# A change to a kernel

A Trainium2 kernel in raw Bass. Each change is traced through the code before it is run; then its result is given, and at the end why.

## The inputs

The reference program's inputs, by name, type and shape:

~~~text
x: float32 [16, 256, 512]
ctx_2048: float32 [16, 256, 512]
L0_attn_qkv_w: float32 [3072, 512]
L0_attn_qkv_b: float32 [3072]
L0_attn_out_w: float32 [512, 2048]
L0_attn_out_b: float32 [512]
L0_attn_sinks: float32 [32]
L0_xattn_ssm_kernel: float32 [32, 512]
L0_xattn_D: float32 [32]
L0_ffn_factors: float32 [8, 512, 512]
L0_ffn_bias: float32 [512]
~~~

## The kernel

This version passes the check below. Parts that the changes do not touch are left out, as marked.

~~~python
import math
from contextlib import ExitStack
import numpy as np
import concourse.bass as bass
from concourse import mybir
F32 = mybir.dt.float32
F32R = mybir.dt.float32r
ALU = mybir.AluOpType
ACT = mybir.ActivationFunctionType
AX = mybir.AxisListType
P = 128
B, T, D = 16, 256, 512
NT = T // P
KD = D // P
HD = 64
NKV, QM = 8, 4
NH = NKV * QM
GS = NKV // 2
GW = (QM + 2) * HD
# ... lines 20 to 22 left out
CHUNK = 2 * (QM + 2) * HD
EPS = 1e-5
SK = P + T
# ... lines 26 to 30 left out
NY = BG * NPAIR
# ... lines 32 to 50 left out
    before = np.where(k <= q, MASKED, 0.0)
# ... lines 52 to 57 left out
def attention_part(nc, x, wqkv, bqkv, wout, bout, sinks, rope, masks, ident, factors, ssm_pad, dcoef,
# ... lines 59 to 62 left out
    with ExitStack() as ctx:
        def sb(name, shape, dt=F32):
            return ctx.enter_context(nc.sbuf_tensor(name, shape, dt))
        def ps(name):
            return ctx.enter_context(nc.psum_tensor(name, [P, 512], F32))
        def sem(name):
            return ctx.enter_context(nc.semaphore(name))
        wh = sb("wh", [P, GS, KD, GW], F32R)
        wl = sb("wl", [P, GS, KD, GW], F32R)
        woh = sb("woh", [P, GS, 2, D], F32R)
        wol = sb("wol", [P, GS, 2, D], F32R)
        bias_sb = sb("bias_sb", [P, GS, GW])
        bo_sb = sb("bo_sb", [P, D])
        sink_sb = sb("sink_sb", [P, NH])
        rope_sb = sb("rope_sb", [P, NT, 2, HD])
        mask_sb = sb("mask_sb", [P, SK])
# ... lines 79 to 86 stand in the diff
        rstd = sb("rstd", [P, NT])
        mhalf = sb("mhalf", [P, NT])
        qk = sb("qk", [P, 2, QM + 1, HD])
        m1 = sb("m1", [P, 2, QM + 1, HD])
# ... lines 91 to 97 stand in the diff
        sk = sb("sk", [P, 4, 2 * NT])
        es = sb("es", [P, 4, 2 * NT])
        pT = sb("pT", [P, 2, 2, SK])
        den = sb("den", [P, 2 * NT])
        rden = sb("rden", [P, 2 * NT])
        o_sb = sb("o_sb", [P, 2, NT, QM, HD])
        oTh = sb("oTh", [P, 2, NT, 2, P], F32R)
        oTl = sb("oTl", [P, 2, NT, 2, P], F32R)
        xb = sb("xb", [P, NT, D])
        x1 = sb("x1", [P, NT, D])
        work = sb("work", [P, 3 * CHUNK])
# ... lines 109 to 112 left out
        ve2 = sb("ve2", [P, NT])
        rs2 = sb("rs2", [P, NT])
        tap0 = sb("tap0", [CH, 2])
        wP = ps("wP")
        tP = ps("tP")
        sP = [ps("sP0"), ps("sP1")]
        pP = ps("pP")
        vP = ps("vP")
        oP = [ps("oP0"), ps("oP1")]
# ... lines 122 to 126 left out
        hi_done = sem("hi_done")
# ... lines 128 to 135 left out
        x_landed = sem("x_landed")
# ... lines 137 to 140 left out
        ve_ready = sem("ve_ready")
        rstd_ready = sem("rstd_ready")
        xn_ready = sem("xn_ready")
        xt_done = sem("xt_done")
        xt_hi = sem("xt_hi")
        xt_lo = sem("xt_lo")
# ... lines 147 to 157 stand in the diff
        sk_ready = sem("sk_ready")
# ... lines 159 to 166 stand in the diff
        o_ready = sem("o_ready")
        ot_done = sem("ot_done")
        ot_hi = sem("ot_hi")
        ot_lo = sem("ot_lo")
        out_done = sem("out_done")
        xb_ready = sem("xb_ready")
        x1_ready = sem("x1_ready")
        ln2_chain = sem("ln2_chain")
        ve2_ready = sem("ve2_ready")
        rs2_ready = sem("rs2_ready")
        x1n_ready = sem("x1n_ready")
        x1t_done = sem("x1t_done")
        x1t_evac = sem("x1t_evac")
# ... lines 180 to 183 left out
        NM, HM = 2 * B // 2, B // 2
        def chunks(gs):
            return [("qkv", g, i) for g in gs for i in range(2)] + [("out", g, i) for g in gs for i in range(2)]
        first_chunks, second_chunks = chunks(range(GS)), chunks(range(GS, NKV))
        NF = len(first_chunks)
        def raw_of(c):
            kind, g, i = c
            if kind == "qkv":
                return wqkv[:, i * 2:i * 2 + 2, g, :], 2 * GW
            return wout[:, 2 * g + i, :], D
        def placed(c, w, wo):
            kind, g, i = c
# ... lines 196 to 201 stand in the diff
            eng.wait_ge(s, value)
        class Body:
            def __init__(self, m, sweep, number=None):
                self.m, self.sweep, self.number = m, sweep, number
                self.first = number == 0
                self.drain = number == NM
                self.joint = number == HM
            def here(self, p, lag):
                n = p - lag
                return not (self.first and n < 0) and not (self.drain and n >= 0)
            def old_sweep(self):
                return 0 if self.joint else self.sweep
        def bodies(eng, body):
            body(Body(0, 0, 0))
            body(Body(1, 0, 1))
            with eng.Fori(2, HM - 1) as m:
                body(Body(m, 0))
            body(Body(HM - 1, 0, HM - 1))
            body(Body(HM, 1, HM))
            body(Body(HM + 1, 1, HM + 1))
            with eng.Fori(HM + 2, NM - 1) as m:
# ... lines 223 to 228 stand in the diff
        def _(sp):
            sp.dma_start(x_in[:], rows(x, 0)).then_inc(x_landed, 16)
            sp.dma_start(id_sb[:], ident).then_inc(id_in, 16)
            def load_raw(n, c):
                src, width = raw_of(c)
                dst = work[:, (n % 3) * CHUNK:(n % 3) * CHUNK + width]
                if c[0] == "qkv":
                    dst = dst.rearrange("p (c n) -> p c n", c=2)
                sp.dma_start(dst, src).then_inc(raw_in[n % 3], 16)
            for n, c in enumerate(first_chunks):
                if n == 2:
                    sp.dma_start(bias_sb[:].rearrange("p g n -> p (g n)"), bqkv[0:GS * GW].partition_broadcast(P)).then_inc(c_in, 16)
                    sp.dma_start(rope_sb[:].rearrange("p t a d -> p t (a d)"), rope).then_inc(c_in, 16)
                if n == 4:
# ... lines 243 to 248 stand in the diff
            sp.dma_start(tap0[:, 0:1], ssm_pad[:, P - 1:P], allow_slow_non_contiguous=True).then_inc(tap_in, 16)
            sp.dma_start(tap0[:, 1:2], dcoef).then_inc(tap_in, 16)
            sp.dma_start(pad_dram, ssm_pad).then_inc(tap_in, 16)
            sp.dma_start(xb[:], rows(x, 0)).then_inc(xb_landed, 16)
            def split_loads(n):
                sp.wait_ge(lo_done, NF + n)
                load_raw(3 * (NF + n), second_chunks[n])
            def split_stores(n):
                kind, g, i = second_chunks[n]
                width = raw_of(second_chunks[n])[1]
                dst = (wq_dram if kind == "qkv" else wo_dram)[g - GS]
                sp.wait_ge(hi_done, NF + n + 1)
                sp.wait_ge(lo_done, NF + n + 1)
                for part in range(2):
                    sp.dma_start(dst[part][:, i * width:(i + 1) * width],
                                 work[:, (part + 1) * CHUNK:(part + 1) * CHUNK + width]).then_inc(spill, 16)
# ... lines 265 to 282 stand in the diff
                        b = 0
                    if not (y.drain or y.number == NM - 1 and a == 1):
                        sp.wait_ge(xn_ready, 4 * m + 2 * a + 2)
                        sp.dma_start(x_in[:], rows(x, b)).then_inc(x_landed, 16)
                    b = 2 * m - 2 + a - B * y.old_sweep()
                    sp.wait_ge(x1_ready, 4 * m - 2 + 2 * a)
                    sp.dma_start(rows(x1_dram if y.old_sweep() else part_dram, b), x1[:]).then_inc(x1_stored, 16)
                    if not (y.drain and a == 1):
                        nb = b + 1
                        late = y.old_sweep() == 1
                        if y.joint and a == 1:
                            nb, late = 0, True
                        if late:
                            sp.wait_ge(x1_stored, 16 * (2 * m - B + a))
                        sp.dma_start(xb[:], rows(part_dram if late else x, nb)).then_inc(xb_landed, 16)
                    if y.old_sweep():
                        sp.wait_ge(x1t_evac, 4 * m - 2 + 2 * a - 2 * B)
                        sp.dma_start(q2_dram[b], x1T).then_inc(x1t_stored, 16)
            bodies(sp, body)
            sp.wait_ge(x1_stored, 16 * 2 * B)
            sp.wait_ge(x1t_stored, 16 * B)
            sp.wait_ge(tap_out, 16)
# ... lines 305 to 319 stand in the diff
                last.then_inc(xt_done, 1)
            def qkv(y, p, j):
                h = 16 * y.m + 2 * p + j
# ... lines 323 to 332 stand in the diff
                wait(pe, qk_ready, h)
                wait(pe, v_ready, h)
# ... lines 335 to 358 stand in the diff
                last.then_inc(qt_done, 1)
# ... lines 360 to 381 stand in the diff
            def pv(y, u, j):
# ... lines 383 to 390 stand in the diff
                for a in range(2):
                    o = vP[:, a * P * 2:a * P * 2 + HD + 1]
                    pe.matmul(o, pT[:, s, a, 0:P], vu[:, 0, :], start=True, stop=True)
                    o = vP[:, a * P * 2 + P:a * P * 2 + P + HD + 1]
                    pe.matmul(o, pT[:, s, a, P:2 * P], vu[:, 0, :], start=True, stop=False)
                    last = pe.matmul(o, pT[:, s, a, 2 * P:3 * P], vu[:, 1, :], start=False, stop=True)
                last.then_inc(pv_done, 1)
# ... lines 398 to 408 stand in the diff
                                            o_sb[:, p % 2, t, 2 * c:2 * c + 2, :].rearrange("p a d -> p (a d)"), id_sb[:])
                last.then_inc(ot_done, 1)
# ... lines 411 to 424 stand in the diff
                    pe.wait_ge(wo_in[g], 32)
                if g == 0:
                    wait(pe, x1_ready, 4 * y.m + 2 * ((p - 5) // 4) - 1 + j)
                steps = [(oTh, woh), (oTl, woh), (oTh, wol)]
                for c in range(2):
                    for n, (a, w) in enumerate(steps):
                        last = pe.matmul(oP[j][:], a[:, (p - 5) % 2, j, c, :], w[:, g, c, :],
                                         start=(g == 0 and c == 0 and n == 0), stop=(g == GS - 1 and c == 1 and n == 2))
# ... lines 433 to 475 stand in the diff
            def split_high(n, src, dst):
                act.copy(dst, src).then_inc(hi_done, 1)
            def second_high(n):
                width = raw_of(second_chunks[n])[1]
                act.wait_ge(raw_in[0], 16 * ((NF + 2) // 3 + n + 1))
                wait(act, spill, 32 * n)
                if n == 0:
                    act.wait_ge(lo_done, NF)
                split_high(n, work[:, 0:width], work[:, CHUNK:CHUNK + width].bitcast(F32R))
            def reload(g):
                act.wait_ge(qkv_done, 16 * (HM - 1) + 2 * (4 + g) + 2)
                act.wait_ge(v_ready, 16 * (HM - 1) + 2 * (4 + g) + 2)
                act.wait_ge(spill, 32 * len(second_chunks))
                act.dma_start(wh[:, g].rearrange("p c n -> p (c n)").bitcast(F32), wq_dram[g, 0]).then_inc(w_in[g], 16)
                act.dma_start(wl[:, g].rearrange("p c n -> p (c n)").bitcast(F32), wq_dram[g, 1]).then_inc(w_in[g], 16)
                act.dma_start(bias_sb[:, g], bqkv[(GS + g) * GW:(GS + g + 1) * GW].partition_broadcast(P)).then_inc(w_in[g], 16)
            def reload_out(g):
# ... lines 493 to 508 stand in the diff
                act.wait_ge(nm_ready, h + 1)
                for a in range(2):
                    for t in range(NT):
                        cols = slice(t * P, P + 2 * t * P)
                        last = act.activation(pr[:, s, a, cols], pr[:, s, a, cols], ACT.Exp,
                                              bias=nm[:, s, 2 * a + t:2 * a + t + 1], scale=SM_SCALE)
                    last.then_inc(exp_done, 1)
# ... lines 516 to 526 stand in the diff
                wait(act, out_done, 2 * u - 2)
                act.copy(oTh[:, p % 2].rearrange("p t c n -> p (t c n)"), tP[:, 0:512]).then_inc(ot_hi, 1)
            def x1_evac(y, p, j):
                n = 4 * y.m - 4 + 2 * (p // 4) - 2 * B + j
# ... lines 531 to 559 stand in the diff
                        reload(3)
                    if y.joint and 2 <= p < 6:
                        reload_out(p - 2)
            bodies(act, body)
        @block.gpsimd
        def _(pool):
            pool.memset(mhalf[:], -0.5).then_inc(mhalf_set, 1)
            pool.memset(vv[:, :, :, HD:HD + 1], 1.0).then_inc(ones_set, 1)
            pool.wait_ge(mhalf_set, 1)
# ... lines 569 to 596 stand in the diff
                            last = pool.tensor_tensor(xb[:, t, :], xb[:, t, :], bo_sb[:], ALU.add)
                        last.then_inc(xb_ready, 1)
                    if y.first:
                        if p > 0:
                            pool.wait_ge(f_in, 16 * p)
                            pool.dma_start(fsum[:], factors[p], accum_op=ALU.add, max_dma_last_dim=4 * D).then_inc(f_in, 16)
                        else:
                            pool.dma_start(fsum[:], factors[0]).then_inc(f_in, 16)
                    if y.first and p == 7:
# ... lines 606 to 610 left out
        def _(dve):
            def layernorm_start(src, st, mvv, ve, chain, n, ready):
                for t in range(NT):
                    last = dve.bn_stats(st[:, t, :], src[:, t, :])
                last.then_inc(chain, 1)
                wait_apart(dve, passed, (chain, n + 1))
                for t in range(NT):
                    last = dve.bn_aggr(mvv[:, t, :], st[:, t, :])
                last.then_inc(chain, 1)
                dve.wait_ge(chain, n + 2)
                dve.tensor_scalar(ve[:], mvv[:, :, 1], EPS, None, ALU.add).then_inc(ready, 1)
            def layernorm_end(dst, src, mvv, rs, done):
                for t in range(NT):
                    dve.tensor_scalar(dst[:, t, :], src[:, t, :], mvv[:, t, 0:1], rs[:, t:t + 1],
                                      ALU.subtract, ALU.mult).then_inc(done, 1)
            def ln1_start(v):
                dve.wait_ge(x_landed, 16 * v + 16)
                layernorm_start(x_in, stats, mv, veps, ln_chain, 2 * v, ve_ready)
            def ln1_end(v):
# ... lines 630 to 641 stand in the diff
                wait(dve, out_done, 2 * u - 2)
                dve.tensor_tensor(oTl[:, p % 2].rearrange("p t c n -> p (t c n)"), tP[:, 0:512],
                                  oTh[:, p % 2].rearrange("p t c n -> p (t c n)").bitcast(F32), ALU.subtract).then_inc(ot_lo, 1)
            def qkv_evac(y, p, j):
# ... lines 646 to 677 stand in the diff
                wait_apart(dve, passed, (mask_landed, 16), (s_done, h + 1), (pt_done, 2 * (h - 3)), (es_ready, h - 3))
                for a in range(2):
                    for t in range(NT):
                        cols = slice(t * P, P + 2 * t * P)
                        last = dve.tensor_tensor_reduce(pr[:, s, a, cols], sP[a][:, cols], mask_sb[:, cols], 1.0, -3.0e38,
                                                        ALU.add, ALU.max, mx[:, s, 2 * a + t:2 * a + t + 1])
                last.then_inc(masked, 1)
                dve.wait_ge(masked, h + 1)
                dve.tensor_scalar(nm[:, s, :], mx[:, s, :], -SM_SCALE, None, ALU.mult).then_inc(nm_ready, 1)
# ... lines 687 to 691 left out
            def normalise(y, u, j):
# ... lines 693 to 697 left out
                dve.tensor_tensor(den[:].unsqueeze(2), v4[:, :, HD:HD + 1], es[:, s, :].unsqueeze(2), ALU.add).then_inc(den_ready, 1)
# ... lines 699 to 702 left out
                    wait(dve, ot_done, 8 * y.m + u - 1)
                dve.tensor_tensor(o_sb[:, u % 2, :, 2 * j:2 * j + 2, :].rearrange("p t a d -> p a t d"),
# ... lines 705 to 722 stand in the diff
                v = 2 * y.m - 2 + a - B
                dve.wait_ge(rs2_ready, v + 1)
                wait(dve, x1t_done, 2 * v)
                layernorm_end(x1n, x1, mv2, rs2, x1n_ready)
# ... lines 727 to 739 stand in the diff
                width = raw_of(second_chunks[n])[1]
                dve.wait_ge(hi_done, NF + n + 1)
                dve.tensor_tensor(work[:, 2 * CHUNK:2 * CHUNK + width].bitcast(F32R), work[:, 0:width],
                                  work[:, CHUNK:CHUNK + width], ALU.subtract).then_inc(lo_done, 1)
# ... lines 744 to 778 stand in the diff
        def sb(name, shape):
            return ctx.enter_context(nc.sbuf_tensor(name, shape, F32))
        def sem(name):
            return ctx.enter_context(nc.semaphore(name))
        kk = sb("kk", [P, 2, KD, 12, BG])
        tap = sb("tap", [P, 2, D])
        kv = sb("kv", [P, 2, KD, NY])
        qs = sb("qs", [P, 2, KD, 12, BG])
# ... lines 787 to 809 left out
        def wait(eng, s, value):
            if isinstance(value, int) and value <= 0:
                return
            eng.wait_ge(s, value)
# ... lines 814 to 825 left out
        def _(pool):
            def body(u, h, bg, s):
# ... lines 828 to 830 left out
                k0 = kk[:, s, :, 0:8, :].rearrange("p c i b -> p c (i b)")
# ... lines 832 to 866 left out
        def _(pe):
            def body(u, h, bg, s):
# ... lines 869 to 871 left out
                for d in range(KD):
                    for c in range(d, KD):
                        last = pe.matmul(y[:, s, c, 0:NY], tap[:, s, d * P:(d + 1) * P], kv[:, s, c - d, :],
# ... lines 875 to 904 left out
def mix_part(nc, x1_dram, big, bias, ident, fsum, out):
    NV = B * NT
    with ExitStack() as ctx:
        def sb(name, shape):
            return ctx.enter_context(nc.sbuf_tensor(name, shape, F32))
        def sem(name):
            return ctx.enter_context(nc.semaphore(name))
# ... lines 912 to 946 left out
        def wait(eng, s, value):
            if isinstance(value, int) and value <= 0:
                return
            eng.wait_ge(s, value)
# ... lines 951 to 975 left out
        def _(act):
# ... lines 977 to 983 left out
            rows = out.rearrange("b (t p) d -> (b t) p d", p=P)
# ... lines 985 to 1007 left out
        def _(pe):
            pe.wait_ge(const_in, 32)
            def body(v, w):
                t, m = w % 2, w // 2
                if has(v, 0):
                    pe.wait_ge(staged[m], 4 * (v - w) + 16)
                    wait(pe, x2_ready, v - 1)
                    for c in range(KD):
                        last = pe.transpose(aP[t][:, c * P:(c + 1) * P], stage[:, m, c, t * P:(t + 1) * P], id3[:])
# ... lines 1017 to 1057 left out
def decoder_layer(nc, x, ctxt, wqkv, bqkv, wout, bout, sinks, ssm_pad, dcoef, factors, bias, rope, masks, ident, out):
# ... lines 1059 to 1061 left out
    with nc.sbuf_tensor("fsum", [P, KD, D], F32) as fsum:
# ... lines 1063 to 1104 left out
~~~

## The check

Each version is built for the chip and then run in the instruction-level simulator with its race detector on. The run must end, and the outputs must be finite and agree with the reference within bounds. A version can fail by a data race, a semaphore race, a deadlock, NaN or inf, wrong values, a read of memory that it has not written, or a refusal by the build. The simulator fills memory that was never written with NaN and refuses most reads of bytes that still belong to an earlier tile.

## Change 1, to the kernel above

~~~diff
--- before.py
+++ after.py
@@ -79,8 +79,8 @@
         id_sb = sb("id_sb", [P, P])
         x_in = sb("x_in", [P, NT, D])
         xn = sb("xn", [P, NT, D])
-        xTh = sb("xTh", [P, NT, KD, P], F32R)
-        xTl = sb("xTl", [P, NT, KD, P], F32R)
+        xTh = sb("xTh", [P, 2, NT, KD, P], F32R)
+        xTl = sb("xTl", [P, 2, NT, KD, P], F32R)
         stats = sb("stats", [P, NT, 6])
         mv = sb("mv", [P, NT, 2])
         veps = sb("veps", [P, NT])
@@ -91,7 +91,8 @@
         m2 = sb("m2", [P, 2, QM + 1, HD])
         qr = sb("qr", [P, 2, QM + 2, HD])
         vv = sb("vv", [P, NKV, NT, HD + 1])
-        qT = sb("qT", [P, 2, 3, T])
+        qTh = sb("qTh", [P, 2, 3, T], F32R)
+        qTl = sb("qTl", [P, 2, 3, T], F32R)
         pr = sb("pr", [P, 4, 2, SK])
         mx = sb("mx", [P, 4, 2 * NT])
         nm = sb("nm", [P, 4, 2 * NT])
@@ -147,11 +148,11 @@
         qkv_done = sem("qkv_done")
         qk_ready = sem("qk_ready")
         v_ready = sem("v_ready")
-        m1_ready = sem("m1_ready")
-        m2_ready = sem("m2_ready")
+        m_ready = sem("m_ready")
         qr_ready = sem("qr_ready")
         qt_done = sem("qt_done")
-        qt_evac = sem("qt_evac")
+        qt_hi = sem("qt_hi")
+        qt_lo = sem("qt_lo")
         s_done = sem("s_done")
         masked = sem("masked")
         nm_ready = sem("nm_ready")
@@ -159,8 +160,7 @@
         exp_done = sem("exp_done")
         es_ready = sem("es_ready")
         pt_done = sem("pt_done")
-        pt_evac0 = sem("pt_evac0")
-        pt_evac1 = sem("pt_evac1")
+        pt_evac = sem("pt_evac")
         pv_done = sem("pv_done")
         den_ready = sem("den_ready")
         rden_ready = sem("rden_ready")
@@ -196,6 +196,13 @@
             if kind == "qkv":
                 return w[:, g % GS, i * 2:i * 2 + 2, :].rearrange("p c n -> p (c n)")
             return wo[:, g % GS, i, :]
+        FIRST_PEELED = 4
+        def first_of(k):
+            return range(min(FIRST_PEELED + 2 * k, NF), min(FIRST_PEELED + 2 * k + 2, NF))
+        def second_step(n):
+            return divmod((NF - FIRST_PEELED) // 2 + n, 16)
+        def second_of(number, k):
+            return [n for n in range(len(second_chunks)) if second_step(n) == (number, k)]
         def wait(eng, s, value):
             if isinstance(value, int) and value <= 0:
                 return
@@ -223,6 +230,8 @@
                 body(Body(m, 1))
             body(Body(NM - 1, 1, NM - 1))
             body(Body(NM, 1, NM))
+        def x_next(y, p, j):
+            return p % 4 in (1, 2) and j == 0 and not (y.drain or y.number == NM - 1 and p >= 4)
         def rows(a, b):
             return a[b].rearrange("(t p) d -> p t d", p=P)
         @block.sync
@@ -243,6 +252,9 @@
                     sp.dma_start(mask_sb[:], masks).then_inc(mask_landed, 16)
                     sp.dma_start(sink_sb[:], sinks.partition_broadcast(P)).then_inc(c_in, 16)
                     sp.dma_start(bo_sb[:], bout.partition_broadcast(P)).then_inc(c_in, 16)
+                if n == 6:
+                    sp.wait_ge(xn_ready, 2)
+                    sp.dma_start(x_in[:], rows(x, 1)).then_inc(x_landed, 16)
                 if n >= 3:
                     sp.wait_ge(lo_done, n - 2)
                 load_raw(n, c)
@@ -265,18 +277,18 @@
             def body(y):
                 m = y.m
                 if y.first:
-                    sp.wait_ge(xn_ready, 2)
-                    sp.dma_start(x_in[:], rows(x, 1)).then_inc(x_landed, 16)
-                    for n in range(len(second_chunks)):
+                    sp.wait_ge(xn_ready, 4)
+                    sp.dma_start(x_in[:], rows(x, 2)).then_inc(x_landed, 16)
+                for n in range(len(second_chunks)):
+                    if y.number == second_step(n)[0]:
                         split_loads(n)
                         split_stores(n)
-                        if n == 9:
-                            sp.wait_ge(xn_ready, 4)
-                            sp.dma_start(x_in[:], rows(x, 2)).then_inc(x_landed, 16)
+                if y.first:
+                    return
+                if y.number == 1:
                     sp.wait_ge(tap_added, 1)
                     sp.wait_ge(tap_in, 48)
                     sp.dma_start(pad_dram[:, P - 1:P], tap0[:, 0:1], allow_slow_non_contiguous=True).then_inc(tap_out, 16)
-                    return
                 for a in range(2):
                     b = 2 * m + a + 1 - B * y.sweep
                     if y.number == HM - 1 and a == 1:
@@ -305,15 +317,37 @@
         @block.tensor
         def _(pe):
             pe.wait_ge(id_in, 16)
-            def x_transposes(y, p, j):
-                v = 2 * y.m + p // 4
-                wait(pe, qt_evac, 16 * y.m + 2 * p - 2 + j)
-                if j == 0:
-                    wait(pe, ot_hi, 8 * y.m + p - 4)
-                    wait(pe, ot_lo, 8 * y.m + p - 4)
-                if y.first and p == 0 and j == 1:
-                    pe.wait_ge(xt_hi, 1)
-                    pe.wait_ge(xt_lo, 1)
+            def tp_free(y, p, j, slot):
+                w = 2 * y.m + p // 4
+                r = p % 4
+                last = slot == "last"
+                q_uses = 16 * NM if y.drain and p > 0 else 16 * y.m + 2 * (p - 1) + j + last
+                o_uses = 8 * NM if y.drain and p >= 4 else 8 * y.m + p - 4
+                x_uses = 2 * (w + 1) + [0, not (j == 0), 1 + (j == 1), 2][r]
+                if r == 1 and j == 0 or r == 2 and j == 0:
+                    x_uses = 2 * (w + 1) + r - 1
+                if y.number in (NM - 1, NM):
+                    x_uses = 4 * B if y.drain or p >= 4 else x_uses
+                x1_uses = 2 * (w - 2 - B) + (0 if r < 3 or j == 0 else 1 if slot == "first" else 2)
+                if y.first or y.drain or y.joint or y.number == NM - 1:
+                    wait(pe, qt_lo, q_uses)
+                    wait(pe, ot_lo, o_uses)
+                    wait(pe, xt_lo, x_uses)
+                    if y.old_sweep():
+                        wait(pe, x1t_evac, x1_uses)
+                elif slot == "last":
+                    pe.wait_ge(qt_lo, q_uses)
+                elif slot == "first":
+                    pe.wait_ge(x1t_evac, x1_uses)
+                elif j == 0:
+                    pe.wait_ge(ot_lo, o_uses)
+                elif r in (1, 2):
+                    pe.wait_ge(xt_lo, x_uses)
+                elif r == 3 and y.old_sweep():
+                    pe.wait_ge(x1t_evac, x1_uses)
+                else:
+                    pe.wait_ge(qt_lo, q_uses)
+            def x_transposes(v, j):
                 pe.wait_ge(xn_ready, 2 * v + j + 1)
                 for c in range(KD):
                     last = pe.transpose(tP[:, c * P:(c + 1) * P], xn[:, j, c * P:(c + 1) * P], id_sb[:])
@@ -323,10 +357,8 @@
                 v = 2 * y.m + p // 4
                 g = p % GS
                 if p % 4 == 0:
-                    pe.wait_ge(xt_hi, 2 * v + j + 1)
                     pe.wait_ge(xt_lo, 2 * v + j + 1)
                 if y.first and p < GS:
-                    pe.wait_ge(hi_done, 2 * p + 2)
                     pe.wait_ge(lo_done, 2 * p + 2)
                 if y.joint and p < GS:
                     pe.wait_ge(w_in[p], 48)
@@ -335,24 +367,13 @@
                 steps = [(xTh, wh), (xTl, wh), (xTh, wl)]
                 for c in range(KD):
                     for n, (a, w) in enumerate(steps):
-                        last = pe.matmul(wP[:, 0:GW], a[:, j, c, :], w[:, g, c, :],
+                        last = pe.matmul(wP[:, 0:GW], a[:, p // 4, j, c, :], w[:, g, c, :],
                                          start=(c == 0 and n == 0), stop=(c == KD - 1 and n == 2))
                 last.then_inc(qkv_done, 1)
             def q_transposes(y, p, j):
                 h = 16 * y.m + 2 * (p - 1) + j
                 pe.wait_ge(qr_ready, h + 1)
-                wait(pe, qt_evac, h)
-                if p % 4 == 0 and not y.drain:
-                    pe.wait_ge(xt_hi, 4 * y.m + p // 2 + j + 1)
-                    pe.wait_ge(xt_lo, 4 * y.m + p // 2 + j + 1)
-                if j == 0:
-                    wait(pe, ot_hi, 8 * y.m + p - 4)
-                    wait(pe, ot_lo, 8 * y.m + p - 4)
-                if y.old_sweep():
-                    if p % 4 == 3 and j == 0:
-                        pe.wait_ge(x1t_evac, 4 * y.m - 2 * B - 2 + 2 * (p // 4))
-                    if p % 4 == 2 and j == 1:
-                        pe.wait_ge(x1t_evac, 4 * y.m - 2 * B - 3 + 2 * (p // 4))
+                tp_free(y, p, j, "middle")
                 for c in range(3):
                     last = pe.transpose(tP[:, c * P:(c + 1) * P],
                                         qr[:, j, 2 * c:2 * c + 2, :].rearrange("p a d -> p (a d)"), id_sb[:])
@@ -360,22 +381,20 @@
             def scores(y, p, j):
                 h = 16 * y.m + 2 * (p - 2) + j
                 s = p % 2
-                pe.wait_ge(qt_evac, h - j + 2)
+                pe.wait_ge(qt_lo, h - j + 2)
                 wait(pe, masked, h)
                 for t in range(NT):
                     for a in range(2):
                         r = slice(a * HD, a * HD + HD)
                         k0 = t * P
-                        last = pe.matmul(sP[a][:, k0:P + 2 * k0], qT[r, s, j, t * P:(t + 1) * P],
-                                         qT[r, s, 2, 0:(t + 1) * P], start=True, stop=True)
+                        for n, (q, k) in enumerate([(qTh, qTh), (qTl, qTh), (qTh, qTl)]):
+                            last = pe.matmul(sP[a][:, k0:P + 2 * k0], q[r, s, j, t * P:(t + 1) * P],
+                                             k[r, s, 2, 0:(t + 1) * P], start=(n == 0), stop=(n == 2))
                 last.then_inc(s_done, 1)
             def p_transposes(y, p, j, a):
                 h = 16 * y.m + 2 * (p - 3) + j
                 pe.wait_ge(exp_done, 2 * h + a + 1)
-                if a == 0:
-                    wait(pe, pt_evac1, h)
-                else:
-                    pe.wait_ge(pt_evac0, h + 1)
+                wait(pe, pt_evac, 2 * h + a)
                 for c in range(3):
                     last = pe.transpose(pP[:, c * P:(c + 1) * P], pr[:, (2 * p + 2 + j) % 4, a, c * P:(c + 1) * P], id_sb[:])
                 last.then_inc(pt_done, 1)
@@ -383,8 +402,7 @@
                 h = 16 * y.m + 2 * u + j
                 s = j % 2
                 vu = vv[:, u % NKV]
-                pe.wait_ge(pt_evac0, h + 1)
-                pe.wait_ge(pt_evac1, h + 1)
+                pe.wait_ge(pt_evac, 2 * h + 2)
                 pe.wait_ge(v_ready, h - j + 2)
                 pe.wait_ge(ones_set, 1)
                 wait(pe, o_ready, h)
@@ -398,11 +416,7 @@
             def o_transposes(y, p):
                 u = 8 * y.m + p - 4
                 pe.wait_ge(o_ready, 2 * u + 2)
-                pe.wait_ge(qt_evac, 16 * NM if y.drain else 2 * u + 8)
-                wait(pe, ot_hi, u)
-                wait(pe, ot_lo, u)
-                if y.drain and p == 3:
-                    pe.wait_ge(x1t_evac, 4 * y.m - 2 * B - 2)
+                tp_free(y, p, 1, "last")
                 for t in range(NT):
                     for c in range(2):
                         last = pe.transpose(tP[:, (2 * t + c) * P:(2 * t + c + 1) * P],
@@ -411,14 +425,11 @@
             def out_projection(y, p, j):
                 u = 8 * y.m + p - 5
                 g = (p - 5) % GS
-                pe.wait_ge(ot_hi, u + 1)
                 pe.wait_ge(ot_lo, u + 1)
                 if y.first:
                     pe.wait_ge(lo_done, 2 * GS + 2 * (p - 5) + 2)
-                    pe.wait_ge(hi_done, 2 * GS + 2 * (p - 5) + 2)
                 if y.number == 1 and p == 0:
                     pe.wait_ge(lo_done, NF)
-                    pe.wait_ge(hi_done, NF)
                 if y.joint and p >= 5:
                     pe.wait_ge(wo_in[g], 32)
                 if y.number == HM + 1 and p == 0:
@@ -433,43 +444,40 @@
                 last.then_inc(out_done, 1)
             def x1_transposes(y, p, j):
                 pe.wait_ge(x1n_ready, 4 * y.m - 4 + 2 * (p // 4) - 2 * B + j + 1)
-                u = 8 * NM if y.drain and p >= 4 else 8 * y.m + p - 4 + j
-                if not y.drain:
-                    pe.wait_ge(qt_evac, 16 * y.m + 2 * p - 1 + j)
-                pe.wait_ge(ot_hi, u)
-                pe.wait_ge(ot_lo, u)
-                if j == 1:
-                    pe.wait_ge(x1t_evac, 4 * y.m - 4 + 2 * (p // 4) - 2 * B + 1)
+                tp_free(y, p, j, "first" if j else "last")
                 for c in range(KD):
                     last = pe.transpose(tP[:, c * P:(c + 1) * P], x1n[:, j, c * P:(c + 1) * P], id_sb[:])
                 last.then_inc(x1t_done, 1)
+            x_transposes(0, 0)
+            pe.wait_ge(xt_lo, 1)
+            x_transposes(0, 1)
             def body(y):
                 for p in range(8):
                     for j in range(2):
-                        fresh = p % 4 == 0 and not y.drain
-                        if fresh:
-                            x_transposes(y, p, j)
                         if y.here(p, 3):
                             p_transposes(y, p, j, 0)
-                        if not fresh and not y.drain:
+                        if not y.drain:
                             qkv(y, p, j)
+                        if p % 4 == 3 and j == 1 and y.old_sweep():
+                            x1_transposes(y, p, j)
                         if y.here(p, 3):
                             p_transposes(y, p, j, 1)
                         if y.here(p, 1):
                             q_transposes(y, p, j)
                         if y.here(p, 2):
                             scores(y, p, j)
+                        if x_next(y, p, j):
+                            tp_free(y, p, j, "last")
+                            x_transposes(2 * y.m + p // 4 + 1, p % 4 - 1)
+                        if p % 4 == 3 and j == 0 and y.old_sweep():
+                            x1_transposes(y, p, j)
+                        if j == 1 and y.here(p, 4):
+                            o_transposes(y, p)
                         u, jj = (p - 4, 1) if j == 0 else (p - 3, 0)
                         if y.here(u, 0):
                             pv(y, u, jj)
-                        if fresh:
-                            qkv(y, p, j)
-                        if j == 1 and y.here(p, 4):
-                            o_transposes(y, p)
                         if y.here(p, 5):
                             out_projection(y, p, j)
-                        if p % 4 == 2 and y.old_sweep():
-                            x1_transposes(y, p, j)
             bodies(pe, body)
         @block.scalar
         def _(act):
@@ -493,16 +501,16 @@
                 act.wait_ge(out_done, 16 * (HM - 1) + 2 * (4 + g) + 2)
                 act.dma_start(woh[:, g].rearrange("p c n -> p (c n)").bitcast(F32), wo_dram[g, 0]).then_inc(wo_in[g], 16)
                 act.dma_start(wol[:, g].rearrange("p c n -> p (c n)").bitcast(F32), wo_dram[g, 1]).then_inc(wo_in[g], 16)
-            def x_high(y, p, j):
-                act.wait_ge(xt_done, 4 * y.m + p // 2 + j + 1)
-                wait(act, qkv_done, 16 * y.m + 2 * p - 1 + j)
-                act.copy(xTh[:, j], tP[:, 0:D].rearrange("p (c t) -> p c t", c=KD)).then_inc(xt_hi, 1)
+            def x_high(v, s, j):
+                act.wait_ge(xt_done, 2 * v + j + 1)
+                wait(act, qkv_done, 8 * v - 8)
+                act.copy(xTh[:, s, j], tP[:, 0:D].rearrange("p (c t) -> p c t", c=KD)).then_inc(xt_hi, 1)
             def q_evac(y, p, j):
                 h = 16 * y.m + 2 * (p - 1) + j
                 act.wait_ge(qt_done, h + 1)
                 wait(act, s_done, h - j - 2)
-                act.copy(qT[:, (p - 1) % 2, :, j * P:(j + 1) * P],
-                         tP[:, 0:3 * P].rearrange("p (c t) -> p c t", c=3)).then_inc(qt_evac, 1)
+                act.copy(qTh[:, (p - 1) % 2, :, j * P:(j + 1) * P],
+                         tP[:, 0:3 * P].rearrange("p (c t) -> p c t", c=3)).then_inc(qt_hi, 1)
             def exps(y, p, j):
                 h = 16 * y.m + 2 * (p - 2) + j
                 s = (2 * p + j) % 4
@@ -516,11 +524,12 @@
                 act.wait_ge(sk_ready, h + 1)
                 wait(act, den_ready, h - 3)
                 act.activation(es[:, s, :], sk[:, s, :], ACT.Exp).then_inc(es_ready, 1)
-            def p_evac(y, p, j):
+            def p_evac(y, p, j, a):
                 h = 16 * y.m + 2 * (p - 3) + j
-                act.wait_ge(pt_done, 2 * h + 1)
-                wait(act, pv_done, h - 1)
-                act.copy(pT[:, j, 0, :], pP[:, 0:SK]).then_inc(pt_evac0, 1)
+                act.wait_ge(pt_done, 2 * h + a + 1)
+                if a == 0:
+                    wait(act, pv_done, h - 1)
+                act.copy(pT[:, j, a, :], pP[:, 0:SK]).then_inc(pt_evac, 1)
             def o_high(y, p):
                 u = 8 * y.m + p - 4
                 act.wait_ge(ot_done, u + 1)
@@ -531,29 +540,38 @@
                 act.wait_ge(x1t_done, n + 1)
                 wait(act, x1t_stored, 8 * (n - j))
                 act.copy(x1T[:, :, j * P:(j + 1) * P], tP[:, 0:D].rearrange("p (c t) -> p c t", c=KD)).then_inc(x1t_evac, 1)
-            for n, c in enumerate(first_chunks):
+            def first_high(n):
+                width = raw_of(first_chunks[n])[1]
                 act.wait_ge(raw_in[n % 3], 16 * (n // 3 + 1))
-                width = raw_of(c)[1]
-                split_high(n, work[:, (n % 3) * CHUNK:(n % 3) * CHUNK + width], placed(c, wh, woh))
-                if n == 1:
-                    x_high(Body(0, 0, 0), 0, 0)
+                split_high(n, work[:, (n % 3) * CHUNK:(n % 3) * CHUNK + width], placed(first_chunks[n], wh, woh))
+            for n in range(FIRST_PEELED):
+                first_high(n)
+                if n < NT:
+                    x_high(0, 0, n)
             def body(y):
                 for p in range(8):
                     for j in range(2):
-                        if p % 4 == 0 and not y.drain and not (y.first and p == 0 and j == 0):
-                            x_high(y, p, j)
                         if y.here(p, 3):
-                            p_evac(y, p, j)
+                            p_evac(y, p, j, 0)
+                        if p % 4 == 3 and j == 1 and y.old_sweep():
+                            x1_evac(y, p, j)
+                        if y.here(p, 3):
+                            p_evac(y, p, j, 1)
                         if y.here(p, 1):
                             q_evac(y, p, j)
+                        if x_next(y, p, j):
+                            x_high(2 * y.m + p // 4 + 1, (p // 4 + 1) % 2, p % 4 - 1)
+                        if p % 4 == 3 and j == 0 and y.old_sweep():
+                            x1_evac(y, p, j)
+                        if j == 1 and y.here(p, 4):
+                            o_high(y, p)
                         if y.here(p, 2):
                             exps(y, p, j)
-                        if j == 1 and y.here(p, 4):
-                            o_high(y, p)
-                        if p % 4 == 2 and y.old_sweep():
-                            x1_evac(y, p, j)
                         if y.first:
-                            second_high(2 * p + j)
+                            for n in first_of(2 * p + j):
+                                first_high(n)
+                        for n in second_of(y.number, 2 * p + j):
+                            second_high(n)
                     if y.number == HM - 1 and p >= 5:
                         reload(p - 5)
                     if y.joint and p == 0:
@@ -569,28 +587,29 @@
             def power(src, dst, ready, done, n):
                 pool.wait_ge(ready, n)
                 pool.tensor_tensor(dst[:], src[:], mhalf[:], ALU.pow).then_inc(done, 1)
-            def sin_part(y, p, j):
+            def cos_sin_parts(y, p, j):
                 h = 16 * y.m + 2 * p + j
                 pool.wait_ge(qk_ready, h + 1)
                 wait(pool, qr_ready, h - 1)
+                pool.tensor_tensor(m1[:, j], qk[:, j], rope_sb[:, j, 0:1, :].broadcast_to([P, QM + 1, HD]), ALU.mult)
                 half = HD // 2
                 for s in range(2):
                     d, o = s * half, (1 - s) * half
                     last = pool.tensor_tensor(m2[:, j, :, d:d + half], qk[:, j, :, o:o + half],
                                               rope_sb[:, j, 1:2, d:d + half].broadcast_to([P, QM + 1, half]), ALU.mult)
-                last.then_inc(m2_ready, 1)
+                last.then_inc(m_ready, 1)
             power(veps, rstd, ve_ready, rstd_ready, 1)
             pool.wait_ge(c_in, 16 * NCONST)
             def body(y):
                 for p in range(8):
                     for j in range(2):
                         if not y.drain:
-                            sin_part(y, p, j)
+                            cos_sin_parts(y, p, j)
+                        if p % 4 == 0 and j == 0 and not (y.drain or y.number == NM - 1 and p == 4):
+                            power(veps, rstd, ve_ready, rstd_ready, 2 * y.m + p // 4 + 2)
+                        if p % 4 == 1 and j == 0 and y.old_sweep():
+                            power(ve2, rs2, ve2_ready, rs2_ready, 2 * y.m - 1 + p // 4 - B)
                     a = p // 4
-                    if p % 4 == 0 and y.old_sweep() and not y.first:
-                        power(ve2, rs2, ve2_ready, rs2_ready, 2 * y.m - 1 + a - B)
-                    if p % 4 == 2 and not (y.drain or y.number == NM - 1 and p == 6):
-                        power(veps, rstd, ve_ready, rstd_ready, 2 * y.m + a + 2)
                     if p % 4 == 3 and not y.old_sweep() and not (y.first and a == 0) and not (y.joint and a == 1):
                         pool.wait_ge(xb_landed, 16 * (2 * y.m + a))
                         for t in range(NT):
@@ -630,12 +649,17 @@
                 dve.wait_ge(rstd_ready, v + 1)
                 wait(dve, xt_done, 2 * v)
                 layernorm_end(xn, x_in, mv, rstd, xn_ready)
-            def x_low(y, p, j):
-                n = 4 * y.m + p // 2 + j
-                dve.wait_ge(xt_hi, n + 1)
-                wait(dve, qkv_done, 16 * y.m + 2 * p - 1 + j)
-                dve.tensor_tensor(xTl[:, j].rearrange("p c t -> p (c t)"), tP[:, 0:D],
-                                  xTh[:, j].rearrange("p c t -> p (c t)").bitcast(F32), ALU.subtract).then_inc(xt_lo, 1)
+            def x_low(v, s, j):
+                dve.wait_ge(xt_hi, 2 * v + j + 1)
+                wait(dve, qkv_done, 8 * v - 8)
+                dve.tensor_tensor(xTl[:, s, j].rearrange("p c t -> p (c t)"), tP[:, 0:D],
+                                  xTh[:, s, j].rearrange("p c t -> p (c t)").bitcast(F32), ALU.subtract).then_inc(xt_lo, 1)
+            def q_low(y, p, j):
+                h = 16 * y.m + 2 * (p - 1) + j
+                dve.wait_ge(qt_hi, h + 1)
+                wait(dve, s_done, h - j - 2)
+                dve.tensor_tensor(qTl[:, (p - 1) % 2, :, j * P:(j + 1) * P], tP[:, 0:3 * P].rearrange("p (c t) -> p c t", c=3),
+                                  qTh[:, (p - 1) % 2, :, j * P:(j + 1) * P].bitcast(F32), ALU.subtract).then_inc(qt_lo, 1)
             def o_low(y, p):
                 u = 8 * y.m + p - 4
                 dve.wait_ge(ot_hi, u + 1)
@@ -646,32 +670,20 @@
                 h = 16 * y.m + 2 * p + j
                 g = p % GS
                 dve.wait_ge(qkv_done, h + 1)
-                wait(dve, m2_ready, h - 1)
+                wait(dve, m_ready, h - 1)
                 if y.joint and p < GS:
                     dve.wait_ge(w_in[g], 48)
                 dve.tensor_tensor(qk[:, j].rearrange("p a d -> p (a d)"), wP[:, 0:RW], bias_sb[:, g, 0:RW],
                                   ALU.add).then_inc(qk_ready, 1)
                 wait(dve, pv_done, h - j - 14)
                 dve.tensor_tensor(vv[:, p, j, 0:HD], wP[:, RW:GW], bias_sb[:, g, RW:GW], ALU.add).then_inc(v_ready, 1)
-            def cos_part(y, p, j):
-                h = 16 * y.m + 2 * p + j
-                dve.wait_ge(qk_ready, h + 1)
-                wait(dve, qr_ready, h - 1)
-                dve.tensor_tensor(m1[:, j], qk[:, j], rope_sb[:, j, 0:1, :].broadcast_to([P, QM + 1, HD]),
-                                  ALU.mult).then_inc(m1_ready, 1)
             def rotate(y, u, j):
                 h = 16 * y.m + 2 * u + j
-                dve.wait_ge(m1_ready, h + 1)
-                dve.wait_ge(m2_ready, h + 1)
+                dve.wait_ge(m_ready, h + 1)
                 wait(dve, qt_done, h - 1)
                 dve.tensor_tensor(qr[:, j, 0:QM], m1[:, j, 0:QM], m2[:, j, 0:QM], ALU.add)
                 dve.tensor_tensor(qr[:, j, QM:QM + 2], m1[:, j, QM:QM + 1].broadcast_to([P, 2, HD]),
                                   m2[:, j, QM:QM + 1].broadcast_to([P, 2, HD]), ALU.add).then_inc(qr_ready, 1)
-            def p_evac(y, p, j):
-                h = 16 * y.m + 2 * (p - 3) + j
-                dve.wait_ge(pt_done, 2 * h + 2)
-                wait(dve, pv_done, h - 1)
-                dve.tensor_copy(pT[:, j, 1, :], pP[:, 0:SK]).then_inc(pt_evac1, 1)
             def mask_max(y, p, j):
                 h = 16 * y.m + 2 * (p - 2) + j
                 s = (2 * p + j) % 4
@@ -705,18 +717,17 @@
                                   vP[:].rearrange("p (a t n) -> p a t n", a=2, t=2)[:, :, :, 0:HD],
                                   rden[:].rearrange("p (a t) -> p a t", a=2).unsqueeze(3).broadcast_to([P, 2, NT, HD]),
                                   ALU.mult).then_inc(o_ready, 1)
-            def residual(y, a):
+            def residual(y, a, t):
                 v = 2 * y.m - 2 + a
                 late = y.old_sweep()
                 if late:
                     dve.wait_ge(xb_landed, 16 * v + 16)
                 else:
                     dve.wait_ge(xb_ready, v + 1)
-                dve.wait_ge(out_done, 8 * v + 8)
+                dve.wait_ge(out_done, 8 * v + 7 + t)
                 wait(dve, x1_stored, 16 * v)
-                for t in range(NT):
-                    dve.tensor_tensor(x1[:, t, :], oP[t][:], xb[:, t, :], ALU.add).then_inc(x1_ready, 1)
-                if late:
+                dve.tensor_tensor(x1[:, t, :], oP[t][:], xb[:, t, :], ALU.add).then_inc(x1_ready, 1)
+                if late and t == NT - 1:
                     dve.wait_ge(x1_ready, 2 * v + 2)
                     layernorm_start(x1, st2, mv2, ve2, ln2_chain, 2 * (v - B), ve2_ready)
             def ln2_end(y, a):
@@ -727,13 +738,16 @@
             dve.wait_ge(mhalf_set, 1)
             ln1_start(0)
             ln1_end(0)
-            for n, c in enumerate(first_chunks):
+            def first_low(n):
+                c = first_chunks[n]
                 width = raw_of(c)[1]
                 dve.wait_ge(hi_done, n + 1)
                 dve.tensor_tensor(placed(c, wl, wol), work[:, (n % 3) * CHUNK:(n % 3) * CHUNK + width],
                                   placed(c, wh, woh).bitcast(F32), ALU.subtract).then_inc(lo_done, 1)
-                if n == 1:
-                    x_low(Body(0, 0, 0), 0, 0)
+            for n in range(FIRST_PEELED):
+                first_low(n)
+                if n < NT:
+                    x_low(0, 0, n)
             dve.wait_ge(c_in, 16 * NCONST)
             dve.wait_ge(ones_set, 1)
             def second_low(n):
@@ -744,35 +758,37 @@
             def body(y):
                 for p in range(8):
                     for j in range(2):
-                        if p % 4 == 0 and not y.drain and not (y.first and p == 0 and j == 0):
-                            x_low(y, p, j)
                         u, jj = (p - 1, 1) if j == 0 else (p, 0)
                         if y.here(u, 0):
                             rotate(y, u, jj)
-                        if y.here(p, 3):
-                            p_evac(y, p, j)
                         if not y.drain:
                             qkv_evac(y, p, j)
-                            cos_part(y, p, j)
+                        if y.here(p, 1):
+                            q_low(y, p, j)
                         if y.here(p, 2):
                             mask_max(y, p, j)
+                        if x_next(y, p, j):
+                            x_low(2 * y.m + p // 4 + 1, (p // 4 + 1) % 2, p % 4 - 1)
+                        if j == 1 and y.here(p, 4):
+                            o_low(y, p)
                         u, jj = (p - 4, 1) if j == 0 else (p - 3, 0)
                         if y.here(u, 0):
                             normalise(y, u, jj)
-                        if j == 1 and y.here(p, 4):
-                            o_low(y, p)
-                        if p % 4 == 1 and not y.first:
-                            if j == 0:
-                                residual(y, p // 4)
-                            elif y.old_sweep():
-                                ln2_end(y, p // 4)
-                        if p % 4 == 2 and not (y.drain or y.number == NM - 1 and p == 6):
+                        if p % 4 == 0 and not (y.drain or y.number == NM - 1 and p == 4):
                             if j == 0:
                                 ln1_start(2 * y.m + p // 4 + 1)
                             else:
                                 ln1_end(2 * y.m + p // 4 + 1)
+                        if not y.first:
+                            if p % 4 == j ^ 1 and p % 4 < 2:
+                                residual(y, p // 4, 1 - j)
+                            if p % 4 == 1 and j == 1 and y.old_sweep():
+                                ln2_end(y, p // 4)
                         if y.first:
-                            second_low(2 * p + j)
+                            for n in first_of(2 * p + j):
+                                first_low(n)
+                        for n in second_of(y.number, 2 * p + j):
+                            second_low(n)
             bodies(dve, body)
 def conv_part(nc, ctx_in, pad_dram, q2_dram, big):
     with ExitStack() as ctx:
~~~

### Trace

1. The hunks, in order.
 - xTh/xTl gain a two-slot dimension. qT becomes qTh and qTl (F32R).
 - Semaphores: m1_ready/m2_ready merge into m_ready, qt_evac becomes qt_hi/qt_lo, pt_evac0/1 merge into pt_evac.
 - New helpers: `first_of`, `second_step`, `second_of`, `x_next`.
 - SP: x load 1 moves to n == 6, load 2 to body 0, and the second-half splits are spread over bodies 0 and 1.
 - PE: `tp_free` guards bank tP. Scores take three F32R products. x and x1 transposes move.
 - ACT: does both p_evac halves, x_high with slot s, and first_high inside body 0.
 - Pool: makes m1 as well as m2, and the powers move.
 - DVE: q_low is new, cos_part and p_evac go, residual is split by t, ln1 moves to p % 4 == 0, and first_low/second_low are spread.

2. Space, in bytes per partition. wh, wl, woh, wol: 81920. bias, bo, sink, rope, mask, id: 11392, giving 93312. x_in and xn: 101504. xTh/xTl at 8192 each: 117888. qk, m1, m2, qr: 128640. vv: 132800. qTh/qTl at 6144 each: 145088. pr: 157376. pT: 163520. o_sb, oTh, oTl, xb, x1: 184000. work: 193216. x1n and x1T, if [P, 1024] floats as their uses imply, add at most 8192: at most 201408. fsum, 8192: at most 209600. Statistics and small tiles: about 0.5 KB. The Trainium skill's SBUF page gives about 208 KiB usable (212992), so at most about 210.1 KB fits on the printed shapes.

3. Does tP lose a guard in a steady trip? Order by slot: (p,0) runs q, then x if r is 1 or 2, or x1 if r is 3. (p,1) runs x1 if r is 3, then q, then o.
 - q at j=0 waits ot_lo 8m+p-4. The previous o is u=8m+p-5, so the count matches.
 - q at j=1, r=1 waits xt_lo 2(w+1)+1, which is x_transposes(w+1,0).
 - r=2 gives +2, and r=3 waits x1t_evac 2(w-2-B)+2.
 - r=0 waits qt_lo equal to its own h.
 - "last" waits for the q of the same slot, and "first" for x1 j=0.
 Each names the immediately preceding user, and every `_lo` follows its `_hi`.

4. Special trips of `tp_free`, with NM=16 and B=16. First, p=1 j=0: q_uses 0, x_uses 2, both x transposes peeled. NM-1, p>=4: x_uses 64, and the last v is 31, so 2·32=64. Drain, p=0 j=1 "last": 256. Drain, p=3 j=0: o_uses 127 (o at p=2 is u=126) and x1_uses 28 (the last n is 27). No value exceeds what earlier slots supply.

5. qTh/qTl reuse: q_evac and q_low wait `s_done, h - j - 2`, which is the end of the scores two groups back. Scores wait `qt_lo, h - j + 2`, so both halves and both j are written. Column ranges 0:128 and 128:384 of a sP bank open one after the other. The second start clears bits, not data. Closed.

6. pT: ACT waits `pv_done, h - 1` at a == 0, and a == 1 follows in its FIFO. The pP bank is refilled only at pt_evac 2h+a. m1 and m2: the last pool instruction increments m_ready. Each core runs its shares in order, and completion needs all eight cores (GPSIMD page of the Trainium skill), so m1 is complete too. xTh slot v%2: `qkv_done, 8 * v - 8` ends the readers of v-2.

7. residual: t=0 runs at (0,1) with out_done 8v+7, and the PE produces it at (0,0). t=1 runs at (1,0) with 8v+8, from (0,1). The next g == 0 projection waits x1_ready 4m-3+j at p=1, which matches.

8. Weight splits in body 0. NF = 4·2+4·2 = 16 and FIRST_PEELED = 4, so `first_of(k)` for k=0..5 covers chunks 4..15. PE at p=2 wants lo_done 6, supplied by slot 0. `second_step(n) = divmod(6 + n, 16)`: n=0..9 land on (0, 6..15), n=10..15 on (1, 0..5). In body 0, SP first waits xn_ready 4 (ln1_end(1) at DVE slot (0,1)) and loads x for v=2. It then runs splits 0..9, each waiting for a DVE low in a later slot. DVE needs v=1 at (0,0), loaded at n == 6, and v=2 at (4,0), already issued. Body 0 runs.

9. Body 1: can DVE get its x in time? x_landed counts 16 per load. Loads issued by the end of SP's body 0 are v=0, v=1 and v=2, so it stands at 48. DVE body 1, slot (0,0), has `if p % 4 == 0 ... ln1_start(2 * y.m + p // 4 + 1)`, that is v=3. Its first line is `dve.wait_ge(x_landed, 16 * v + 16)`, so it needs 64.

10. Where is load 3? In SP's body(1), `b = 2 * m + a + 1` is 3 at a=0, inside `for a in range(2)`. Before that loop stands `for n in range(len(second_chunks)): if y.number == second_step(n)[0]: split_loads(n); split_stores(n)`, and number 1 takes n=10..15. split_loads(10) waits lo_done 26, which body 0 supplied. split_stores(10) waits hi_done 27 and `lo_done, NF + n + 1` = 27.

11. Who gives lo_done 27? Only second_low(10) on DVE, scheduled by `second_of(1, 0)`: body 1, slot (0,0), at the end of that slot. The ln1_start(3) call sits earlier in the same slot, and VectorE's queue is strict FIFO. So DVE waits for load 3, SP issues load 3 only after store 10, and store 10 waits for DVE's low of chunk 10.

12. Can another increment break the cycle? x_landed is incremented only by the x_in loads, all of which are SP's. The ACT DMAs printed are reloads on w_in and wo_in. The guard on ln1_start exempts only the drain and NM-1. The earlier code ran all second splits in body 0 and ln1 at p % 4 == 2, so this cycle is new. It involves no timing choice.

13. Weighing: steps 3 to 7 leave no race or stale read on the printed lines, and space fits. The DVE–SP cycle at body 1, slot (0,0) is certain on every schedule, before any output is finished. The forecast is a deadlock, with SP waiting lo_done 27 and DVE waiting x_landed 64.

Verdict before the run: it deadlocks (chance of passing: 4 in 100).

### Result

The version deadlocked.

~~~text
DeadlockException: Deadlock detected!
simulate(): machine quiescent with 16 timeline(s) still parked — deadlock:
  Core 0: SP waits for DVE, DVE waits for SP.
  The program has branches, so an instruction said to be still to come may never run.
  Core 0: SP is stuck at I-160 (DMACopy, kernel.py:275): lo_done (Sem108) is 26 and must be >= 27. DVE I-13857 (TensorTensor, kernel.py:756) would add 1, but comes 6 instructions after I-13848, where DVE is stuck; 5 more instructions would add to it.
  Core 0: DVE is stuck at I-13848 (BNStats, kernel.py:633): x_landed (Sem122) is 48 and must be >= 64. SP I-196 (DMACopy, kernel.py:298) would add 16, but comes 24 instructions after I-160, where SP is stuck; 12 more instructions would add to it.
~~~

## Trying a fix

Steps 9 to 11 found this cycle. SP's `lo_done` 26 against 27 is `split_stores(10)`, and DVE's `x_landed` 48 against 64 is `ln1_start(3)`, queued before `second_low(10)`. Load 3 must precede the splits of body 1; the other loads may keep their places.

~~~diff
--- before.py
+++ after.py
@@ -280,4 +280,7 @@
                     sp.wait_ge(xn_ready, 4)
                     sp.dma_start(x_in[:], rows(x, 2)).then_inc(x_landed, 16)
+                if y.number == 1:
+                    sp.wait_ge(xn_ready, 6)
+                    sp.dma_start(x_in[:], rows(x, 3)).then_inc(x_landed, 16)
                 for n in range(len(second_chunks)):
                     if y.number == second_step(n)[0]:
@@ -294,5 +297,5 @@
                     if y.number == HM - 1 and a == 1:
                         b = 0
-                    if not (y.drain or y.number == NM - 1 and a == 1):
+                    if not (y.drain or y.number == NM - 1 and a == 1 or y.number == 1 and a == 0):
                         sp.wait_ge(xn_ready, 4 * m + 2 * a + 2)
                         sp.dma_start(x_in[:], rows(x, b)).then_inc(x_landed, 16)
~~~

Load 3 now waits only `xn_ready` 6, supplied by `ln1_end(2)` in body 0, and is issued once, so later counts of `x_landed` stay. Splits 10 to 15 end with DVE slot (2,1), before Pool needs `xb_landed` 32 at p=3 and DVE needs load 4 at (4,0). The risk is a later fault in the second sweep or the drain, hidden by the early stop; the printed `tp_free` counts look sound. Chance of passing: 84 in 100.

The patched version passed the check.

The pass confirms that load 3 placed before the splits frees both engines; the patched version was not run on a chip. The patch cures the fault and gives up nothing: `xn_ready` 6 comes from an earlier DVE slot than the low that store 9 waited for. "Load 3 must precede the splits of body 1" is too strong: it has to precede only the `lo_done` wait in `split_stores(10)`.

## Why change 1 failed

The deciding rule: each instruction stream runs its waits in program order, so an increment queued behind a blocked wait cannot release it. Before the change, all sixteen second splits stood in SP's body 0, ahead of load 3, but DVE ran every low they waited for in its own body 0, ahead of `ln1_start(3)`, so no such cycle closed. The Trainium skill's page on debugging hangs lists unsatisfiable semaphore waits as a cause of hangs, so a chip would hang too (not run).

The trace in hindsight. Steps 9 to 11 decided it, and the run stopped where they said. Two side remarks are inexact, and neither touches the verdict. Step 1 says load 2 moves to body 0, but it was issued there before and only moves to the start of that body. Step 3's wait on `x1t_evac` at r=3 holds only where `y.old_sweep()` is 1; in the first sweep no x1 transposes run and that slot waits `qt_lo`.

Step 2 rests partly on the left-out shapes of x1n and x1T and marked them as inferred. The result settles that the build accepted the kernel and that SP and DVE both reach body 1. The patched version keeps the guards of steps 3 to 7 unchanged, and its pass supports their closing in the simulator.

To carry over. When work that two engines hand to each other is moved within their streams, write out both orders for the bodies it touches, and check that each wait's count can be reached by increments that do not themselves stand behind that wait, directly or through another engine.
